# First version of a DLRM tower: embedding gathers, bilinear pair interactions in split float32r, and the top MLP, in two hand-synchronised blocks

A Trainium2 kernel in raw Bass, reviewed for correctness before it was run.

## The reference

~~~python
import numpy as np
import jax
import jax.numpy as jnp
def _softmax(x, axis=-1):
    return jax.nn.softmax(x, axis=axis)
def _gelu(x):
    return jax.nn.gelu(x, approximate=True)
def _silu(x):
    return jax.nn.silu(x)
def _sigmoid(x):
    return jax.nn.sigmoid(x)
def _layernorm(x, axis=-1, eps=1e-05):
    m = jnp.mean(x, axis=axis, keepdims=True)
    v = jnp.var(x, axis=axis, keepdims=True)
    return (x - m) / jnp.sqrt(v + eps)
def _scatter_add(tgt, idx, src, axis=0):
    return tgt.at[idx].add(src)
def _segment_sum(src, seg, n):
    return jax.ops.segment_sum(src, seg, n)
kernel_name = 'mk_dlrm_tower_d1_rec_r8_eb6332'
def setup_inputs(seed: int=0):
    np.random.seed(seed)
    _w = jnp.asarray
    def _rec_inputs():
        import jax
        import jax.numpy as jnp
        _tk = jax.random.key(seed)
        dense_ctx = jax.random.normal(jax.random.fold_in(_tk, 190), (2048, 16), jnp.float32)
        ids = jnp.stack([jax.random.randint(jax.random.fold_in(_tk, 200 + f), (2048,), 0, v, jnp.int32) for f, v in enumerate([1250, 1000, 1250, 12500, 1250, 1250, 125000, 125000, 1250, 125000, 1250, 1250, 12500, 1000, 12500, 1250, 12500, 12500, 1000, 12500, 1250, 1000, 1250, 12500, 1250, 1000, 1250, 1250, 1000, 1250, 1000, 1000])], axis=1)
        tbl_0 = 0.05 * jax.random.normal(jax.random.fold_in(_tk, 500 + 0), (1250, 64), jnp.float32)
        tbl_1 = 0.05 * jax.random.normal(jax.random.fold_in(_tk, 500 + 1), (1000, 64), jnp.float32)
        tbl_2 = 0.05 * jax.random.normal(jax.random.fold_in(_tk, 500 + 2), (1250, 64), jnp.float32)
        tbl_3 = 0.05 * jax.random.normal(jax.random.fold_in(_tk, 500 + 3), (12500, 64), jnp.float32)
        tbl_4 = 0.05 * jax.random.normal(jax.random.fold_in(_tk, 500 + 4), (1250, 64), jnp.float32)
        tbl_5 = 0.05 * jax.random.normal(jax.random.fold_in(_tk, 500 + 5), (1250, 64), jnp.float32)
        tbl_6 = 0.05 * jax.random.normal(jax.random.fold_in(_tk, 500 + 6), (125000, 64), jnp.float32)
        tbl_7 = 0.05 * jax.random.normal(jax.random.fold_in(_tk, 500 + 7), (125000, 64), jnp.float32)
        tbl_8 = 0.05 * jax.random.normal(jax.random.fold_in(_tk, 500 + 8), (1250, 64), jnp.float32)
        tbl_9 = 0.05 * jax.random.normal(jax.random.fold_in(_tk, 500 + 9), (125000, 64), jnp.float32)
        tbl_10 = 0.05 * jax.random.normal(jax.random.fold_in(_tk, 500 + 10), (1250, 64), jnp.float32)
        tbl_11 = 0.05 * jax.random.normal(jax.random.fold_in(_tk, 500 + 11), (1250, 64), jnp.float32)
        tbl_12 = 0.05 * jax.random.normal(jax.random.fold_in(_tk, 500 + 12), (12500, 64), jnp.float32)
        tbl_13 = 0.05 * jax.random.normal(jax.random.fold_in(_tk, 500 + 13), (1000, 64), jnp.float32)
        tbl_14 = 0.05 * jax.random.normal(jax.random.fold_in(_tk, 500 + 14), (12500, 64), jnp.float32)
        tbl_15 = 0.05 * jax.random.normal(jax.random.fold_in(_tk, 500 + 15), (1250, 64), jnp.float32)
        tbl_16 = 0.05 * jax.random.normal(jax.random.fold_in(_tk, 500 + 16), (12500, 64), jnp.float32)
        tbl_17 = 0.05 * jax.random.normal(jax.random.fold_in(_tk, 500 + 17), (12500, 64), jnp.float32)
        tbl_18 = 0.05 * jax.random.normal(jax.random.fold_in(_tk, 500 + 18), (1000, 64), jnp.float32)
        tbl_19 = 0.05 * jax.random.normal(jax.random.fold_in(_tk, 500 + 19), (12500, 64), jnp.float32)
        tbl_20 = 0.05 * jax.random.normal(jax.random.fold_in(_tk, 500 + 20), (1250, 64), jnp.float32)
        tbl_21 = 0.05 * jax.random.normal(jax.random.fold_in(_tk, 500 + 21), (1000, 64), jnp.float32)
        tbl_22 = 0.05 * jax.random.normal(jax.random.fold_in(_tk, 500 + 22), (1250, 64), jnp.float32)
        tbl_23 = 0.05 * jax.random.normal(jax.random.fold_in(_tk, 500 + 23), (12500, 64), jnp.float32)
        tbl_24 = 0.05 * jax.random.normal(jax.random.fold_in(_tk, 500 + 24), (1250, 64), jnp.float32)
        tbl_25 = 0.05 * jax.random.normal(jax.random.fold_in(_tk, 500 + 25), (1000, 64), jnp.float32)
        tbl_26 = 0.05 * jax.random.normal(jax.random.fold_in(_tk, 500 + 26), (1250, 64), jnp.float32)
        tbl_27 = 0.05 * jax.random.normal(jax.random.fold_in(_tk, 500 + 27), (1250, 64), jnp.float32)
        tbl_28 = 0.05 * jax.random.normal(jax.random.fold_in(_tk, 500 + 28), (1000, 64), jnp.float32)
        tbl_29 = 0.05 * jax.random.normal(jax.random.fold_in(_tk, 500 + 29), (1250, 64), jnp.float32)
        tbl_30 = 0.05 * jax.random.normal(jax.random.fold_in(_tk, 500 + 30), (1000, 64), jnp.float32)
        tbl_31 = 0.05 * jax.random.normal(jax.random.fold_in(_tk, 500 + 31), (1000, 64), jnp.float32)
        _rk = jax.random.fold_in(_tk, 7)
        W_top1 = 0.0441942 * jax.random.normal(jax.random.fold_in(_tk, 801), (512, 512), jnp.float32)
        W_top2 = 0.0441942 * jax.random.normal(jax.random.fold_in(_tk, 802), (512, 256), jnp.float32)
        W_top3 = 0.0625 * jax.random.normal(jax.random.fold_in(_tk, 803), (256, 1), jnp.float32)
        b_top1 = jnp.zeros((512,), jnp.float32)
        b_top2 = jnp.zeros((256,), jnp.float32)
        return (dense_ctx, ids, tbl_0, tbl_1, tbl_2, tbl_3, tbl_4, tbl_5, tbl_6, tbl_7, tbl_8, tbl_9, tbl_10, tbl_11, tbl_12, tbl_13, tbl_14, tbl_15, tbl_16, tbl_17, tbl_18, tbl_19, tbl_20, tbl_21, tbl_22, tbl_23, tbl_24, tbl_25, tbl_26, tbl_27, tbl_28, tbl_29, tbl_30, tbl_31, W_top1, b_top1, W_top2, b_top2, W_top3)
    dense_ctx, ids, tbl_0, tbl_1, tbl_2, tbl_3, tbl_4, tbl_5, tbl_6, tbl_7, tbl_8, tbl_9, tbl_10, tbl_11, tbl_12, tbl_13, tbl_14, tbl_15, tbl_16, tbl_17, tbl_18, tbl_19, tbl_20, tbl_21, tbl_22, tbl_23, tbl_24, tbl_25, tbl_26, tbl_27, tbl_28, tbl_29, tbl_30, tbl_31, W_top1, b_top1, W_top2, b_top2, W_top3 = _rec_inputs()
    def _L0_rec_setup():
        import jax, jax.numpy as jnp
        import numpy as np
        key = jax.random.key(seed)
        k1, k2 = jax.random.split(key)
        B, F, D = (512, 32, 64)
        P = F * (F - 1) // 2
        x = jax.random.normal(k1, (B, F, D), dtype=jnp.float32)
        W = jax.random.normal(k2, (P, D, D), dtype=jnp.float32) * (1.0 / np.sqrt(D))
        return {'x': x, 'W': W}
    _L0_rec_all = _L0_rec_setup()
    _L0_rec_in = {k: v for k, v in _L0_rec_all.items() if k in ('W',)}
    del _L0_rec_all
    return {'dense_ctx': dense_ctx, 'ids': ids, 'tbl_0': tbl_0, 'tbl_1': tbl_1, 'tbl_2': tbl_2, 'tbl_3': tbl_3, 'tbl_4': tbl_4, 'tbl_5': tbl_5, 'tbl_6': tbl_6, 'tbl_7': tbl_7, 'tbl_8': tbl_8, 'tbl_9': tbl_9, 'tbl_10': tbl_10, 'tbl_11': tbl_11, 'tbl_12': tbl_12, 'tbl_13': tbl_13, 'tbl_14': tbl_14, 'tbl_15': tbl_15, 'tbl_16': tbl_16, 'tbl_17': tbl_17, 'tbl_18': tbl_18, 'tbl_19': tbl_19, 'tbl_20': tbl_20, 'tbl_21': tbl_21, 'tbl_22': tbl_22, 'tbl_23': tbl_23, 'tbl_24': tbl_24, 'tbl_25': tbl_25, 'tbl_26': tbl_26, 'tbl_27': tbl_27, 'tbl_28': tbl_28, 'tbl_29': tbl_29, 'tbl_30': tbl_30, 'tbl_31': tbl_31, 'W_top1': W_top1, 'b_top1': b_top1, 'W_top2': W_top2, 'b_top2': b_top2, 'W_top3': W_top3, 'L0_rec_W': _L0_rec_in['W']}
def reference(dense_ctx, ids, tbl_0, tbl_1, tbl_2, tbl_3, tbl_4, tbl_5, tbl_6, tbl_7, tbl_8, tbl_9, tbl_10, tbl_11, tbl_12, tbl_13, tbl_14, tbl_15, tbl_16, tbl_17, tbl_18, tbl_19, tbl_20, tbl_21, tbl_22, tbl_23, tbl_24, tbl_25, tbl_26, tbl_27, tbl_28, tbl_29, tbl_30, tbl_31, W_top1, b_top1, W_top2, b_top2, W_top3, L0_rec_W):
    import jax
    import jax.numpy as jnp
    def _L0_rec_ref(x, W):
        import jax, jax.numpy as jnp
        import numpy as np
        F = x.shape[1]
        idx_i, idx_j = np.triu_indices(F, k=1)
        xi = x[:, idx_i, :]
        xj = x[:, idx_j, :]
        left = jnp.einsum('bpd,pde->bpe', xi, W)
        out = jnp.sum(left * xj, axis=-1)
        return out
    e = jnp.stack([tbl_0[ids[:, 0]], tbl_1[ids[:, 1]], tbl_2[ids[:, 2]], tbl_3[ids[:, 3]], tbl_4[ids[:, 4]], tbl_5[ids[:, 5]], tbl_6[ids[:, 6]], tbl_7[ids[:, 7]], tbl_8[ids[:, 8]], tbl_9[ids[:, 9]], tbl_10[ids[:, 10]], tbl_11[ids[:, 11]], tbl_12[ids[:, 12]], tbl_13[ids[:, 13]], tbl_14[ids[:, 14]], tbl_15[ids[:, 15]], tbl_16[ids[:, 16]], tbl_17[ids[:, 17]], tbl_18[ids[:, 18]], tbl_19[ids[:, 19]], tbl_20[ids[:, 20]], tbl_21[ids[:, 21]], tbl_22[ids[:, 22]], tbl_23[ids[:, 23]], tbl_24[ids[:, 24]], tbl_25[ids[:, 25]], tbl_26[ids[:, 26]], tbl_27[ids[:, 27]], tbl_28[ids[:, 28]], tbl_29[ids[:, 29]], tbl_30[ids[:, 30]], tbl_31[ids[:, 31]]], axis=1)
    z = _L0_rec_ref(e, L0_rec_W)
    z = z.reshape(z.shape[0], -1)
    h = jnp.concatenate([z, dense_ctx], axis=1)
    h = jnp.maximum(h @ W_top1 + b_top1, 0.0)
    h = jnp.maximum(h @ W_top2 + b_top2, 0.0)
    y = h @ W_top3
    return y
_drawn_inputs = setup_inputs
def setup_inputs(seed=0):
    import zlib
    import numpy as np
    out = dict(_drawn_inputs(seed))
    spreads = {'b_top1': (0.0, 0.1), 'b_top2': (0.0, 0.1)}
    factors = {}
    for name, (base, spread) in spreads.items():
        noise = np.random.default_rng([zlib.crc32(name.encode()), seed]).standard_normal(out[name].shape)
        drawn = base * np.exp(spread * noise) if base else spread * noise
        out[name] = jnp.asarray(drawn.astype(out[name].dtype))
    for name, factor in factors.items():
        out[name] = (out[name] * factor).astype(out[name].dtype)
    return out
~~~

## The kernel

A first version; none has passed the check yet.

The kernel gathers 32 embeddings per sample and transposes them on TensorE. It computes all 496 bilinear pair products two pairs at a time, with weights and activations split into a float32r high part and a remainder, those of the weights stacked over the 128 contraction rows. Selector matmuls reduce the products into four 128-row chunks of z, which go to DRAM in a permuted row order along with a matching permuted copy of `W_top1`. A second block runs the three dense layers on those buffers. The pair weights stay in SBUF for all four batch blocks, and the engines follow one common step list ordered by semaphores.

~~~python
from contextlib import ExitStack
import concourse.bass as bass
import concourse.mybir as mybir
import numpy as np
F32 = mybir.dt.float32
F32R = mybir.dt.float32r
I32 = mybir.dt.int32
ALU = mybir.AluOpType
ACT = mybir.ActivationFunctionType
F, D, P = 32, 64, 128
BATCH, BLK = 2048, 512
NBLK = BATCH // BLK
TB = BLK // P
DUO = 2 * D
GROUPS = list(range(F - 2, -1, -1))
DUOS = [(i, m) for i in GROUPS for m in range((i + 1) // 2, F // 2)]
NDUO = len(DUOS)
NUNIT = NDUO // 2
NQUAD = NDUO // 4
QCH = 16
NCH = NQUAD // QCH
NGRP = len(GROUPS)
FIRST = {i: next(d for d, (g, _) in enumerate(DUOS) if g == i) for i in GROUPS}
LAST = {i: max(d for d, (g, _) in enumerate(DUOS) if g == i) for i in GROUPS}
NRAW = 4
NWRAW = 2
NPROD = 4
NLEFT = 2
LAG = 2
def pair_index(i, j):
    return i * F - i * (i + 1) // 2 + (j - i - 1)
def halves(d):
    i, m = DUOS[d]
    return [pair_index(i, j) if j > i else None for j in (2 * m, 2 * m + 1)]
EMPTY = [d for d in range(NDUO) if halves(d)[0] is None]
def quad_runs(n):
    runs = []
    for c, p in enumerate(h for d in range(4 * n, 4 * n + 4) for h in halves(d)):
        if p is None:
            continue
        if runs and runs[-1][0] + runs[-1][2] == c and runs[-1][1] + runs[-1][2] == p:
            runs[-1][2] += 1
        else:
            runs.append([c, p, 1])
    return [(c * D, p, k) for c, p, k in runs]
def quad_spans(n):
    spans = []
    for c, _, k in quad_runs(n):
        if spans and spans[-1][1] == c:
            spans[-1][1] = c + k * D
        else:
            spans.append([c, c + k * D])
    return spans
def z_row(d):
    return d // (4 * QCH), 32 * (d % 4) + 2 * (d // 4 % QCH)
def block_steps():
    steps = [("twin", F // 2 - 1), ("f", F - 2), ("x", F // 2 - 1), ("twin", F // 2 - 2)]
    n = 0
    for i in GROUPS:
        if i > 0:
            if (i - 1) % 2 == 0:
                steps.append(("x", (i - 1) // 2))
            steps.append(("f", i - 1))
            if (i - 1) % 2 == 0 and i > 1 and i < F - 1:
                steps.append(("twin", (i - 1) // 2 - 1))
        for d in range(FIRST[i], LAST[i] + 1):
            steps.append(("left", d))
            if d == 4 * n + 3 + LAG:
                steps.append(("sum", n))
                n += 1
    return steps + [("sum", k) for k in range(n, NQUAD)]
def wait(engine, semaphore, value):
    if not isinstance(value, int) or value > 0:
        engine.wait_ge(semaphore, value)
STEPS = block_steps()
F_COUNT = {i: F - 1 - i for i in GROUPS}
X_COUNT = {m: F // 2 - m for m in range(F // 2)}
def interactions(nc, ids, tables, w_pair, w_top1, z_dram, w1_dram):
    with ExitStack() as ctx:
        sb = lambda name, shape, dt=F32: ctx.enter_context(nc.sbuf_tensor(name, shape, dt))
        ps = lambda name, shape: ctx.enter_context(nc.psum_tensor(name, shape, F32))
        sem = lambda name: ctx.enter_context(nc.semaphore(name))
        w_split = sb("w_split", [P, NDUO, DUO], F32R)
        w_raw = sb("w_raw", [P, NWRAW, 4 * DUO])
        xT = sb("xT", [P, F // 2, BLK])
        x_split = sb("x_split", [P, 2, 2, BLK], F32R)
        rows = sb("rows", [P, NRAW, TB, 4, D])
        prod = sb("prod", [P, NPROD, 2, BLK])
        z_out = sb("z_out", [P, BLK])
        ids_now = sb("ids_now", [P, TB, F], I32)
        ident = sb("ident", [P, P])
        pick = sb("pick", [P, 64])
        left = ps("left", [P, 2 * NLEFT, BLK])
        z_ps = ps("z_ps", [P, BLK])
        f_ps = ps("f_ps", [P, 2, BLK])
        x_ps = ps("x_ps", [P, BLK])
        ids_loaded = sem("ids_loaded")
        const_set = sem("const_set")
        consts = sem("consts")
        w_zeroed = sem("w_zeroed")
        rows_loaded = [sem(f"rows_loaded{r}") for r in range(NRAW)]
        w_loaded = [sem(f"w_loaded{r}") for r in range(NWRAW)]
        w_hi = sem("w_hi")
        w_ready = sem("w_ready")
        pairs_begun = sem("pairs_begun")
        twinned = sem("twinned")
        f_in_psum = sem("f_in_psum")
        x_in_psum = sem("x_in_psum")
        f_hi = sem("f_hi")
        f_ready = sem("f_ready")
        x_ready = sem("x_ready")
        left_done = sem("left_done")
        prod_ready = sem("prod_ready")
        sum_done = sem("sum_done")
        z_copied = sem("z_copied")
        z_stored = sem("z_stored")
        w1_moved = sem("w1_moved")
        block = ctx.enter_context(nc.Block())
        @block.sync
        def _(sp):
            def store_z(b, c):
                sp.wait_ge(z_copied, NCH * b + c + 1)
                sp.dma_start(z_dram[b, :, c, :], z_out[:, :]).then_inc(z_stored, 16)
            for n in range(NQUAD):
                if n >= NWRAW:
                    sp.wait_ge(w_ready, n - NWRAW + 1)
                for c, p, k in quad_runs(n):
                    for half in (0, D):
                        sp.dma_start(w_raw[half:half + D, n % NWRAW, c:c + k * D].rearrange("d (p e) -> d p e", e=D),
                                     w_pair[p:p + k, :, :].rearrange("p d e -> d p e")).then_inc(w_loaded[n % NWRAW], 16)
                if n % QCH == 8 and n > QCH:
                    store_z(0, n // QCH - 1)
            store_z(0, NCH - 1)
            sp.wait_ge(w_zeroed, 1)
            zeros = w_split[0:8, EMPTY[0], 0:D].bitcast(F32)
            for c in range(NCH):
                for d in range(4 * QCH * c, 4 * QCH * (c + 1)):
                    _, r = z_row(d)
                    lower, upper = halves(d)
                    if lower is None:
                        sp.dma_start(w1_dram[r, c, :].rearrange("(a n) -> a n", n=D), zeros).then_inc(w1_moved, 16)
                        sp.dma_start(w1_dram[r + 1:r + 2, c, :], w_top1[upper:upper + 1, :]).then_inc(w1_moved, 16)
                    else:
                        sp.dma_start(w1_dram[r:r + 2, c, :], w_top1[lower:lower + 2, :]).then_inc(w1_moved, 16)
                store_z(1, c)
            with sp.Fori(2, NBLK) as b:
                for c in range(NCH):
                    store_z(b, c)
            sp.wait_ge(z_stored, 16 * NCH * NBLK)
            sp.wait_ge(w1_moved, 16 * (NDUO + F // 2))
        @block.gpsimd
        def _(pool):
            nc.gpsimd.memset(ident[:, :], 0.0).then_inc(const_set, 1)
            nc.gpsimd.memset(pick[:, :], 0.0).then_inc(const_set, 1)
            pool.wait_ge(const_set, 2)
            nc.gpsimd.affine_select(out=ident[:, :], in_=ident[:, :], compare_op=ALU.not_equal, fill=1.0,
                                    base=0, pattern=[[-1, P]], channel_multiplier=1).then_inc(consts, 1)
            pool.wait_ge(consts, 1)
            nc.gpsimd.memset(pick[0:D, 30:31], 1.0).then_inc(consts, 1)
            pool.wait_ge(consts, 2)
            nc.gpsimd.memset(pick[D:P, 31:32], 1.0).then_inc(consts, 1)
            ids_v = ids.rearrange("(t p) f -> p t f", p=P)
            def body(b):
                for r in range(NRAW):
                    wait(pool, rows_loaded[r], 16 * 2 * TB * (F // 2 // NRAW) * b)
                pool.dma_start(ids_now[:, :, :], ids_v[:, bass.ds(b * TB, TB), :]).then_inc(ids_loaded, 16)
                pool.wait_ge(ids_loaded, 16 * b + 16)
                for s in range(F // 2):
                    m = F // 2 - 1 - s
                    r = s % NRAW
                    before = 2 * (s - NRAW) + 1 if s >= NRAW else 2 * (s - NRAW + F // 2) + 1 - NGRP
                    wait(pool, f_in_psum, NGRP * b + before)
                    pool.sem_inc(pairs_begun, 1)
                    for f in (2 * m + 1, 2 * m):
                        for t in range(TB):
                            pool.indirect_dma_start(
                                rows[:, r, t, 3 * (f % 2), :], None, tables[f],
                                bass.IndirectOffsetOnAxis(ap=ids_now[:, t, f:f + 1], axis=0),
                            ).then_inc(rows_loaded[r], 16)
            body(0)
            with pool.Fori(1, NBLK) as b:
                body(b)
        @block.scalar
        def _(act):
            def split_w(n):
                loads = sum(2 * len(quad_runs(k)) for k in range(n % NWRAW, n + 1, NWRAW))
                act.wait_ge(w_loaded[n % NWRAW], 16 * loads)
                flat = w_split[:, 4 * n:4 * n + 4, :].rearrange("p d c -> p (d c)")
                for a, e in quad_spans(n):
                    last = nc.scalar.activation(flat[:, a:e], w_raw[:, n % NWRAW, a:e], ACT.Copy)
                last.then_inc(w_hi, 1)
            def body(b, with_w):
                w_next = 0
                for kind, v in STEPS:
                    if with_w and kind == "left" and v % 4 == 0:
                        while w_next < min(NQUAD, v // 4 + 3):
                            split_w(w_next)
                            w_next += 1
                    if kind == "twin":
                        s = F // 2 - 1 - v
                        wait(act, rows_loaded[s % NRAW], 16 * 2 * TB * (F // 2 // NRAW * b + s // NRAW + 1))
                        nc.scalar.activation(rows[:, s % NRAW, :, 1:3, :], rows[:, s % NRAW, :, 0:4:3, :],
                                             ACT.Copy).then_inc(twinned, 1)
                    if kind == "f":
                        wait(act, f_in_psum, NGRP * b + F_COUNT[v])
                        wait(act, left_done, NDUO * b + (LAST[v + 2] + 1 if v + 2 in LAST else 0))
                        nc.scalar.activation(x_split[:, v % 2, 0, :], f_ps[:, v % 2, :], ACT.Copy).then_inc(f_hi, 1)
                    if kind == "x":
                        wait(act, x_in_psum, F // 2 * b + X_COUNT[v])
                        wait(act, prod_ready, NUNIT * b)
                        nc.scalar.activation(xT[:, v, :], x_ps[:, :], ACT.Copy).then_inc(x_ready, 1)
                    if kind == "sum" and v % QCH == QCH - 1:
                        c = v // QCH
                        wait(act, sum_done, NQUAD * b + v + 1)
                        wait(act, z_stored, 16 * (NCH * b + c))
                        nc.scalar.activation(z_out[:, :], z_ps[:, :], ACT.Copy).then_inc(z_copied, 1)
            body(0, True)
            with act.Fori(1, NBLK) as b:
                body(b, False)
        @block.vector
        def _(dve):
            for d in EMPTY:
                last = nc.vector.memset(w_split[:, d, 0:D].bitcast(F32), 0.0)
            last.then_inc(w_zeroed, 1)
            def split_w(n):
                dve.wait_ge(w_hi, n + 1)
                flat = w_split[:, 4 * n:4 * n + 4, :].rearrange("p d c -> p (d c)")
                for a, e in quad_spans(n):
                    last = nc.vector.tensor_tensor(flat[D:P, a:e], w_raw[D:P, n % NWRAW, a:e], flat[D:P, a:e], ALU.subtract)
                last.then_inc(w_ready, 1)
            def body(b, with_w):
                w_next = 0
                for kind, v in STEPS:
                    if with_w and kind == "left" and v % 4 == 0:
                        while w_next < min(NQUAD, v // 4 + 3):
                            split_w(w_next)
                            w_next += 1
                    if kind == "f":
                        wait(dve, f_hi, NGRP * b + F_COUNT[v])
                        nc.vector.tensor_tensor(x_split[:, v % 2, 1, :], f_ps[:, v % 2, :], x_split[:, v % 2, 0, :],
                                                ALU.subtract).then_inc(f_ready, 1)
                    if kind == "left" and v % 2 == 1:
                        u = v // 2
                        m0, m1 = DUOS[v - 1][1], DUOS[v][1]
                        wait(dve, left_done, NDUO * b + v + 1)
                        wait(dve, x_ready, F // 2 * b + X_COUNT[min(m0, m1)])
                        wait(dve, sum_done, NQUAD * b + max(0, (u - NPROD) // 2 + 1))
                        if m0 == m1:
                            other = xT[:, m0:m0 + 1, :].to_broadcast([P, 2, BLK])
                        else:
                            step = m1 - m0
                            other = xT[:, m0:m1 + 1:step, :] if step > 0 else xT[:, m0:m1 - 1 if m1 else None:step, :]
                        nc.vector.tensor_tensor(prod[:, u % NPROD, :, :], left[:, 2 * (u % NLEFT):2 * (u % NLEFT) + 2, :],
                                                other, ALU.mult).then_inc(prod_ready, 1)
            body(0, True)
            with dve.Fori(1, NBLK) as b:
                body(b, False)
        @block.tensor
        def _(pe):
            pe.wait_ge(consts, 3)
            def body(b):
                for kind, v in STEPS:
                    if kind in "fx":
                        m = v // 2 if kind == "f" else v
                        r = (F // 2 - 1 - m) % NRAW
                        wait(pe, twinned, F // 2 * b + F // 2 - m)
                    if kind == "f":
                        wait(pe, f_ready, NGRP * b + max(0, F_COUNT[v] - 2))
                        for t in range(TB):
                            twice = rows[:, r, t, 2 * (v % 2):2 * (v % 2) + 2, :].rearrange("p f d -> p (f d)")
                            last = nc.tensor.transpose(f_ps[:, v % 2, t * P:(t + 1) * P], twice, ident[:, :])
                        last.then_inc(f_in_psum, 1)
                    if kind == "x":
                        wait(pe, x_ready, F // 2 * b + X_COUNT[v] - 1)
                        for t in range(TB):
                            both = rows[:, r, t, 1:3, :].rearrange("p f d -> p (f d)")
                            last = nc.tensor.transpose(x_ps[:, t * P:(t + 1) * P], both, ident[:, :])
                        last.then_inc(x_in_psum, 1)
                    if kind == "left":
                        i, u = DUOS[v][0], v // 2
                        if v == FIRST[i]:
                            wait(pe, f_ready, NGRP * b + F_COUNT[i])
                        if v % 4 == 0:
                            pe.wait_ge(w_ready, v // 4 + 1)
                        if v % 2 == 0:
                            wait(pe, prod_ready, NUNIT * b + max(0, u - NLEFT + 1))
                        for part in range(2):
                            last = nc.tensor.matmul(left[:, v % (2 * NLEFT), :], w_split[:, v, :],
                                                    x_split[:, i % 2, part, :], start=part == 0, stop=part == 1)
                        last.then_inc(left_done, 1)
                    if kind == "sum":
                        wait(pe, prod_ready, NUNIT * b + 2 * v + 2)
                        k = v % QCH
                        if k == 0:
                            wait(pe, z_copied, NCH * b + v // QCH)
                        for t in range(4):
                            last = nc.tensor.matmul(z_ps[32 * t:32 * t + 32, :], pick[:, 30 - 2 * k:62 - 2 * k],
                                                    prod[:, (2 * v + t // 2) % NPROD, t % 2, :],
                                                    start=k == 0, stop=k == QCH - 1)
                        last.then_inc(sum_done, 1)
            body(0)
            with pe.Fori(1, NBLK) as b:
                body(b)
def top(nc, z_dram, w1_dram, dense, w_top1, b_top1, w_top2, b_top2, w_top3, y):
    H1, H2 = w_top2.shape
    ND = dense.shape[1]
    K1, K2 = H1 // P, H2 // P
    NPAIR = w_top1.shape[0] - ND
    with ExitStack() as ctx:
        sb = lambda name, shape, dt=F32: ctx.enter_context(nc.sbuf_tensor(name, shape, dt))
        ps = lambda name, shape: ctx.enter_context(nc.psum_tensor(name, shape, F32))
        sem = lambda name: ctx.enter_context(nc.semaphore(name))
        w1 = sb("w1", [P, NCH, H1])
        w1d = sb("w1d", [ND, H1])
        w2 = sb("w2", [P, K1, H2])
        w3 = sb("w3", [P, K2])
        b1 = sb("b1", [P, K1])
        b2 = sb("b2", [P, K2])
        ident2 = sb("ident2", [P, P])
        zT = sb("zT", [P, NBLK, NCH, BLK])
        dense_sb = sb("dense_sb", [P, BATCH // P, ND])
        denseT = sb("denseT", [ND, BATCH])
        h1T = sb("h1T", [P, 2, K1, BLK])
        h2T = sb("h2T", [P, 2, K2, BLK])
        y_sb = sb("y_sb", [1, BATCH])
        d_ps = ps("d_ps", [ND, BLK])
        h1_ps = ps("h1_ps", [P, 2, BLK])
        h2_ps = ps("h2_ps", [P, 2, BLK])
        y_ps = ps("y_ps", [1, BLK])
        w_in = sem("w_in")
        z_in = [sem(f"z_in{b}") for b in range(NBLK)]
        dense_in = sem("dense_in")
        id_zero = sem("id_zero")
        id_set = sem("id_set")
        d_in_psum = sem("d_in_psum")
        d_ready = sem("d_ready")
        h1_in_psum = sem("h1_in_psum")
        h1_ready = sem("h1_ready")
        h2_in_psum = sem("h2_in_psum")
        h2_ready = sem("h2_ready")
        y_in_psum = sem("y_in_psum")
        y_ready = sem("y_ready")
        y_out = sem("y_out")
        N_W = 6
        block = ctx.enter_context(nc.Block())
        @block.sync
        def _(sp):
            sp.dma_start(dense_sb[:, :, :], dense.rearrange("(t p) k -> p t k", p=P)).then_inc(dense_in, 16)
            sp.dma_start(zT[:, 0, :, :], z_dram[0, :, :, :]).then_inc(z_in[0], 16)
            sp.dma_start(w1[:, :, :], w1_dram[:, :, :]).then_inc(w_in, 16)
            sp.dma_start(w1d[:, :], w_top1[NPAIR:NPAIR + ND, :]).then_inc(w_in, 16)
            sp.dma_start(b1[:, :], b_top1.rearrange("(k p) -> p k", p=P), allow_slow_non_contiguous=True).then_inc(w_in, 16)
            sp.dma_start(b2[:, :], b_top2.rearrange("(k p) -> p k", p=P), allow_slow_non_contiguous=True).then_inc(w_in, 16)
            sp.dma_start(w3[:, :], w_top3.rearrange("(k p) o -> p (k o)", p=P), allow_slow_non_contiguous=True).then_inc(w_in, 16)
            sp.dma_start(w2[:, :, :], w_top2.rearrange("(k p) n -> p k n", p=P)).then_inc(w_in, 16)
            for b in range(1, NBLK):
                sp.dma_start(zT[:, b, :, :], z_dram[b, :, :, :]).then_inc(z_in[b], 16)
            sp.wait_ge(y_ready, NBLK)
            sp.dma_start(y.rearrange("b o -> o b"), y_sb[:, :]).then_inc(y_out, 16)
            sp.wait_ge(y_out, 16)
        @block.gpsimd
        def _(pool):
            nc.gpsimd.memset(ident2[:, :], 0.0).then_inc(id_zero, 1)
            pool.wait_ge(id_zero, 1)
            nc.gpsimd.affine_select(out=ident2[:, :], in_=ident2[:, :], compare_op=ALU.not_equal, fill=1.0,
                                    base=0, pattern=[[-1, P]], channel_multiplier=1).then_inc(id_set, 1)
        @block.tensor
        def _(pe):
            pe.wait_ge(id_set, 1)
            pe.wait_ge(dense_in, 16)
            for b in range(NBLK):
                if b:
                    pe.wait_ge(d_ready, b)
                for t in range(TB):
                    last = nc.tensor.transpose(d_ps[:, t * P:(t + 1) * P], dense_sb[:, TB * b + t, :], ident2[:, :])
                last.then_inc(d_in_psum, 1)
            pe.wait_ge(w_in, 16 * N_W)
            pe.wait_ge(d_ready, NBLK)
            for b in range(NBLK):
                pe.wait_ge(z_in[b], 16)
                for q in range(K1):
                    n = K1 * b + q
                    if n >= 2:
                        pe.wait_ge(h1_ready, n - 1)
                    for c in range(NCH):
                        nc.tensor.matmul(h1_ps[:, n % 2, :], w1[:, c, q * P:(q + 1) * P], zT[:, b, c, :],
                                         start=c == 0, stop=False)
                    nc.tensor.matmul(h1_ps[:, n % 2, :], w1d[:, q * P:(q + 1) * P], denseT[:, b * BLK:(b + 1) * BLK],
                                     start=False, stop=True).then_inc(h1_in_psum, 1)
                pe.wait_ge(h1_ready, K1 * (b + 1))
                for q in range(K2):
                    n = K2 * b + q
                    if n >= 2:
                        pe.wait_ge(h2_ready, n - 1)
                    for c in range(K1):
                        last = nc.tensor.matmul(h2_ps[:, n % 2, :], w2[:, c, q * P:(q + 1) * P], h1T[:, b % 2, c, :],
                                                start=c == 0, stop=c == K1 - 1)
                    last.then_inc(h2_in_psum, 1)
                pe.wait_ge(h2_ready, K2 * (b + 1))
                if b:
                    pe.wait_ge(y_ready, b)
                for c in range(K2):
                    last = nc.tensor.matmul(y_ps[:, :], w3[:, c:c + 1], h2T[:, b % 2, c, :], start=c == 0, stop=c == K2 - 1)
                last.then_inc(y_in_psum, 1)
        @block.scalar
        def _(act):
            for b in range(NBLK):
                act.wait_ge(d_in_psum, b + 1)
                nc.scalar.activation(denseT[:, b * BLK:(b + 1) * BLK], d_ps[:, :], ACT.Copy).then_inc(d_ready, 1)
            act.wait_ge(w_in, 16 * N_W)
            for b in range(NBLK):
                for q in range(K1):
                    act.wait_ge(h1_in_psum, K1 * b + q + 1)
                    if b >= 2:
                        act.wait_ge(h2_in_psum, K2 * (b - 1))
                    nc.scalar.activation(h1T[:, b % 2, q, :], h1_ps[:, (K1 * b + q) % 2, :], ACT.Relu,
                                         bias=b1[:, q:q + 1]).then_inc(h1_ready, 1)
                for q in range(K2):
                    act.wait_ge(h2_in_psum, K2 * b + q + 1)
                    if b >= 2:
                        act.wait_ge(y_in_psum, b - 1)
                    nc.scalar.activation(h2T[:, b % 2, q, :], h2_ps[:, (K2 * b + q) % 2, :], ACT.Relu,
                                         bias=b2[:, q:q + 1]).then_inc(h2_ready, 1)
                act.wait_ge(y_in_psum, b + 1)
                nc.scalar.activation(y_sb[:, b * BLK:(b + 1) * BLK], y_ps[:, :], ACT.Copy).then_inc(y_ready, 1)
def build(nc, t):
    z_dram = nc.dram_tensor("z_dram", (NBLK, P, NCH, BLK), F32, kind="Internal").ap()
    w1_dram = nc.dram_tensor("w1_dram", (P, NCH, t["W_top1"].shape[1]), F32, kind="Internal").ap()
    interactions(nc, t["ids"], [t[f"tbl_{f}"] for f in range(F)], t["L0_rec_W"], t["W_top1"], z_dram, w1_dram)
    top(nc, z_dram, w1_dram, t["dense_ctx"], t["W_top1"], t["b_top1"], t["W_top2"], t["b_top2"], t["W_top3"], t["y"])
def kernel(**inputs):
    import concourse.bacc as bacc
    from concourse.bass_utils import run_bass_kernel_spmd
    nc = bacc.Bacc("TRN2", target_bir_lowering=False, num_devices=1)
    arrays, tensors = {}, {}
    for name, value in inputs.items():
        a = np.ascontiguousarray(value)
        arrays[f"in_{name}"] = a
        tensors[name] = nc.dram_tensor(f"in_{name}", a.shape, mybir.dt.from_np(a.dtype), kind="ExternalInput").ap()
    tensors["y"] = nc.dram_tensor("out_y", (BATCH, 1), F32, kind="ExternalOutput").ap()
    build(nc, tensors)
    result = run_bass_kernel_spmd(nc, [arrays], core_ids=[0])
    return result.results[0]["out_y"]
~~~

## The check

The check is the build for the chip, then a run in the instruction-level simulator with its race detector on. The run must end, and the outputs must be finite and agree with the reference within bounds. The ways it can end:

A. it passes
B. a data race: two accesses to the same memory (SBUF, PSUM or DRAM) that nothing orders, a PSUM bank conflict among them
C. a semaphore race: a wait that different increments can meet, or an increment or clear that is not ordered with a wait and can change what the wait sees
D. deadlock or hang: instructions wait on each other for ever, whether the build finds the cycle, the simulator stops, or the run times out
E. NaN or inf turns up in an output or on the way
F. wrong values: finite, but they differ from the reference by more than the check allows
G. a read of memory that was never written or still holds another tile's data, or an access out of bounds
H. the build refuses the kernel: no space, an operand or instruction that the hardware rules do not allow, or a check of the builder such as low-precision accumulation
I. the chip stops the program with an error

## The review, before the run

Sizes: there are 256 duos, 128 units, 64 quads, 31 groups and 16 empty halves. The first block's SBUF tensors sum to 212,224 bytes per partition. The Trainium skill's SBUF page leaves about 208 KiB (212,992), so roughly 768 bytes remain. PSUM is 4 + 1 + 2 + 1 = 8 banks. Both fit, SBUF narrowly.

`rows`: the gathers write only indices 0 and 3, and ACT's twin step writes 1:3. The refill of a slot waits on `f_in_psum`. For s=4 that is count 1, met after `f` 30 but possibly before `x` 15 has read the slot. `x` reads only `1:3`, so the gather does not touch its bytes. The later twin on that slot follows ACT's own wait on `x_in_psum`. Across blocks, `2s - 6` equals `25 + 2s - 31`, the count of the previous occupant's even transpose. Safe.

`rows_loaded[r]` takes 8 gathers × 16 = 128 per fill and 512 per block, as the waits say. A slot's next gathers start only after ACT has consumed the last fill, so two fills never share a count. `ids_now` is rewritten only after all 512·b have arrived.

`w_raw`: SP waits `w_ready >= n-1` before refilling, and `w_hi` then `w_ready` chains ACT's read to DVE's. The count `2 * len(quad_runs(k))` matches the two partition halves. Empty columns are neither loaded nor read by the splits. `w_split` there is zeroed before any `w_ready`.

`x_split`: ACT waits for `LAST[v + 2] + 1`, and DVE's remainder follows `f_hi`. `f_ps`: PE waits `F_COUNT[v] - 2`, so the old bank is drained by both readers. `x_ps` and `xT` are covered by `X_COUNT[v] - 1` and `NUNIT * b`.

`left`: unit u waits `prod_ready >= u-1`, which frees slot u-2. `prod`: unit u waits for sum `(u-4)//2`, which is right at u=3 (0), u=4 (1) and u=5 (1). Sum n sits after duo 4n+5 and needs units up to 2n+1, so the step order has no cycle.

SP against ACT: at n=24 SP needs `w_ready >= 23`, reached at duo 80, after sum 15 (duo 65). Sum 31 (duo 129) needs the first store, issued at n=24. Stores at n=40 and n=56 repeat the pattern. No deadlock found.

`z_ps`: four outputs land in four partition quadrants, each with its own start at k=0. The Trainium skill's PSUM page clears written bits per bank and quadrant, so the accumulations do not disturb each other. `pick[:, 30-2k:62-2k]` lands on rows 2k and 2k+1, matching `z_row`. `w1_dram` receives all 512 rows, and `w1_moved` counts 256 + 16 copies.

Second block: six loads match `N_W`. `h1_ps`, `h2_ps`, `h1T`, `h2T` and `y_ps` reuse waits are exact. Every first-block DMA is waited for before the block ends. Safety here rests on the block boundary being a barrier and on new semaphores starting at zero.

Numerics: [hi W; lo W] against hi x and then lo x yields all four partial products, so float32r rounding is compensated. Empty rows of z are finite zeros against zero weights.

The doubtful points are what the builder accepts. Unit 4 (duos 8 and 9) slices `xT[:, 15:12:-2, :]`, a negative step. `w_split` is float32r, yet its empty halves are written by `memset(...bitcast(F32), 0.0)`; a rule that every producer round to float32r would refuse it. `"(k p) o -> p (k o)"` merges a strided axis with a unit axis. The SBUF margin also belongs here. The float32r memset together with the negative slice deserves the least trust.

A 0.46, B 0.07, C 0.06, D 0.05, E 0.01, F 0.05, G 0.03, H 0.26, I 0.01

Forecast: A

## The result

The version passed the check.

## Why

The pass settles that nothing in the printed version fails this check. No earlier try and no run with a part left out is shown, so the reasons below are read from the code.

**Gathered rows.** The gathers write only indices 0 and 3, through `rows[:, r, t, 3 * (f % 2), :]`. The refill at s=4 waits for `f_in_psum` count 1, which is `f` 30. PE may not yet have done `x` 15, but that transpose reads `rows[:, r, t, 1:3, :]`, the copies made by ACT. Had it read indices 0 and 3 directly, this refill would have raced with it. For s=5 the count is 3, which covers `f` 29 and `f` 28, and `x` 14 stands before `f` 28 in PE's order. Across blocks, `2 * (s - NRAW + F // 2) + 1 - NGRP` is 2s-6. For s=0 that is count 25 of the earlier block, the transpose of feature 6, the last `f` reader of the slot's former occupant.

**DMA counts.** Each `rows_loaded[r]` gains 128 per fill. The refill waits for transposes that follow ACT's wait on the same fill, so two fills never share a count. `w_raw` is refilled only after `sp.wait_ge(w_ready, n - NWRAW + 1)`, which follows ACT's copy and DVE's subtraction. ACT waits on `z_stored` before it rewrites `z_out`, so only one store is in flight.

**PSUM.** PE rewrites a bank of `f_ps` at `F_COUNT[v] - 2`, which from `f` 28 on equals `F_COUNT[v + 2]`: both readers of that bank are finished. Unit u of `left` waits for u-1 products, which frees u-2, the unit that held the same two banks. For an even u from 4 on, a wait one product short could let PE write a bank DVE still reads; for an odd u from 3 on, the wait of the sum just before it already asks for the same products. The four outputs in `z_ps` start at partitions 0, 32, 64 and 96. A first matmul clears written bits per bank and quadrant, as the review says, so the four groups keep separate bits.

**Products.** Sum n reads units 2n and 2n+1. DVE waits for `(u - NPROD) // 2 + 1` sums, which gives 0 at u=3 and 1 at u=4 and u=5. Units 4 and 5 reuse the slots that sum 0 reads. Sum 0 also stands before duo 6 in PE's order, so DVE's wait on `left_done` for duo 9 or 11 already covers this reuse if matmuls complete in order; the sum count states it directly.

**Progress.** SP needs `w_ready` 23 at n=24, and the split schedule `v // 4 + 3` reaches it at duo 80. ACT first needs that store at sum 31, after duo 129.

**Values.** An empty half has zeroed weights, so its z row is zero, and `w1_dram` receives a zero row for it. `pick[:, 30 - 2 * k:62 - 2 * k]` puts the two sums on rows 2k and 2k+1, as `z_row` does. The matmul over the stacked high and low weights, run for the high and the low part of x, sums all four partial products. Leaving out the `part` 1 matmul would drop the low part of x; how large the error would then be is not run.

**Build.** By count the first block takes 212,224 bytes of SBUF per partition and all 8 PSUM banks. The pass shows that the builder accepts this size, the float32r tile zeroed through `.bitcast(F32)`, and the slice with step -2 in unit 4.

The evidence does not show the size of the numerical error. It also does not separate which waits are essential from which are implied by others.

## On a chip

The pass says nothing about how the chip rounds to float32r, on which the size of the high and low parts rests; nothing shown settles that. The order of instructions within one engine, on which every `last.then_inc` rests, has support in the Trainium skill's PSUM page for matmuls, which start and complete in program order. For ScalarE and VectorE the page gives strict FIFO queues, which does not by itself say that writes complete in that order. A run on a chip is not shown.

## The review in hindsight

The forecast was right. What decided it was working out the reuse waits with numbers, above all the refill at s=4, where the count lets the gather run before `x` 15 and only the indices `1:3` keep the two apart.

The 0.26 on a refused build came from three acceptance questions and the narrow SBUF margin. None of these could be closed by a line of code, and the review named them as doubtful; the pass has now answered them.

There is one real gap. Many signals cover several instructions through `last.then_inc`: the four transposes of an `f` step, the spans of `split_w`, and the memsets behind `w_zeroed`. PE's reads of the zeroed halves depend on it too, since "`w_split` there is zeroed before any `w_ready`" holds only if DVE completes in order. The review relied on this without naming it as an assumption.

## What to carry to other kernels

When a buffer slot is refilled on a count from one kind of reader, list every other reader of the slot and check which bytes each one touches; a copy at other indices can make an early refill safe. Evaluate wait formulas with floor division and offsets at the first few values and at the loop boundary. Where one signal stands for several instructions, state that it rests on in-order completion in that engine, and check that the engine gives it. When groups that each have their own start are open at once in a PSUM bank, check that each keeps to its own 32-partition quadrant.
